# A change to a kernel

A Trainium2 kernel in raw Bass. Each change is traced through the code before it is run; then its result is given, and at the end why.

## The inputs

The reference program's inputs, by name, type and shape:

~~~text
L0_attn_a_x: float32 [4, 1024, 128]
L0_attn_a_w_in: float32 [128, 128]
L0_attn_a_w_x: float32 [128, 96]
L0_attn_a_w_dt: float32 [64, 128]
L0_attn_a_b_dt: float32 [128]
L0_attn_a_A_log: float32 [128, 16]
L0_attn_a_Dp: float32 [128]
L0_attn_b_w_in: float32 [128, 384]
L0_attn_b_b_in: float32 [384]
L0_attn_b_w_conv: float32 [384, 1, 3]
L0_attn_b_b_conv: float32 [384]
L0_attn_b_w1: float32 [3, 64]
L0_attn_b_b1: float32 [64]
L0_attn_b_w2: float32 [64, 64]
L0_attn_b_b2: float32 [64]
L0_attn_b_w3: float32 [64, 128]
L0_attn_b_filt_bias: float32 [128]
L0_attn_b_w_out: float32 [128, 128]
L0_attn_b_b_out: float32 [128]
L0_ffn_Wr: float32 [128, 8]
L0_ffn_br: float32 [8]
L0_ffn_W1: float32 [8, 128, 128]
L0_ffn_b1: float32 [8, 128]
L0_ffn_W2: float32 [8, 128, 128]
L0_ffn_b2: float32 [8, 128]
~~~

## The kernel

This version passes the check below. Parts that the changes do not touch are left out, as marked.

~~~python
from contextlib import ExitStack
import numpy as np
import concourse.bass as bass
from concourse import mybir
F32 = mybir.dt.float32
BF16 = mybir.dt.bfloat16
I32 = mybir.dt.int32
ALU = mybir.AluOpType
ACT = mybir.ActivationFunctionType
AX = mybir.AxisListType.X
P = 128
BATCH, SEQ, D = 4, 1024, 128
TOKENS = BATCH * SEQ
TILES = TOKENS // P
BT = SEQ // P
HALF = SEQ // 2
HT = HALF // P
# ... lines 18 to 21 left out
PARTS = 3
QUARTER = 32
QG = QUARTER // GROUP
EXPERTS = 8
CAP = TOKENS // EXPERTS
TAPS = 3
FW = 64
# ... lines 29 to 31 left out
NUMBER, FACTOR, SHIFT, GATE = D, D + 1, D + 2, D + 3
WIDE = D + 4
PREPARED = 16 * (2 * BATCH + 1)
C_ID, C_FLIP, C_TRI = 0, P, 2 * P
# ... lines 36 to 57 left out
CREDIT = 2 * GROUPS
class Plan:
    ENGINES = ("sync", "tensor", "vector", "scalar", "gpsimd")
    def __init__(self, nc, ctx, memory, tag=""):
        self.nc, self.ctx, self.memory = nc, ctx, memory
        self.stages = {e: [] for e in self.ENGINES}
        self.owned = {e: [] for e in self.ENGINES}
        self.passed = {e: self.dma_sem("passed_" + e + tag) for e in ("sync", "gpsimd")}
    def sb(self, name, shape, dt=F32):
        return self.memory.enter_context(self.nc.sbuf_tensor(name, shape, dt))
    def dma_sem(self, name):
        return self.ctx.enter_context(self.nc.semaphore(name))
# ... lines 70 to 73 left out
    def sems(self, owner, names):
        return [self.sem(owner, n) for n in names.split()]
# ... lines 76 to 90 left out
def need(eng, sem, count):
    eng.wait_ge(sem, count + CREDIT)
def alone(plan, eng, name):
    eng.sem_inc(plan.passed[name], 1)
def bank(ps, i, n=1):
    return ps[:, i * HALF:(i + n) * HALF]
def by_tile(a):
    return a.rearrange("p (i d) -> p i d", d=D)
def build(nc, t):
    with ExitStack() as ctx:
        ps = ctx.enter_context(nc.psum_tensor("ps", [P, 8 * HALF], F32))
        plan = Plan(nc, ctx, ctx)
        m = {"x": plan.sb("x", [P, TILES, WIDE]),
             "const": plan.sb("const", [P, C_END]),
# ... lines 105 to 111 left out
             "slots": [nc.dram_tensor(f"slots{i}", (2 * TOKENS, WIDE), F32).ap() for i in range(2)],
             "answers": nc.dram_tensor("answers", (2 * TOKENS, D), F32).ap(), "out": t["out"].rearrange("b s d -> (b s) d"),
             "steps": nc.dram_tensor("steps", (P, BATCH * PARTS * SEQ), BF16).ap(),
             "taps": nc.dram_tensor("taps", (1, 4 * P), F32).ap()}
# ... lines 116 to 129 left out
    x, const = m["x"], m["const"]
    sb = plan.sb
    ident = const[:, C_ID:C_ID + P]
# ... lines 133 to 143 left out
    stats, moments = sb("in_stats", [P, 2, HT, 6]), sb("in_moments", [P, 2, HT, 2])
# ... lines 145 to 154 left out
    weights_in, ident_in, consts_in, a_in = (plan.dma_sem(n) for n in ("weights_in", "ident_in", "consts_in", "a_in"))
# ... lines 156 to 443 left out
        def steps(b, q):
            need(pe, xt_ready, 2 * b + q + 1)
            need(pe, z_taken, 2 * b + q)
            if b + q == 0:
                need(pe, fold_done, 3)
            pe.matmul(bank(ps, 2), w_z[:, :], xn_t[:, q, :], start=True, stop=True).then_inc(z_psum, 1)
# ... lines 450 to 527 left out
    x, const, u_all = m["x"], m["const"], m["u"]
    inp, c_rows, sel, red, stack = m["inp"], m["c_rows"], m["sel"], m["red"], m["stack"]
    ident = const[:, C_ID:C_ID + P]
# ... lines 531 to 534 left out
    decay_ready, y_taken, x_added, weights, logits_taken = plan.sems("scalar", "decay_ready y_taken x_added weights logits_taken")
# ... lines 536 to 567 left out
        def logits(b, q):
            need(pe, y_taken, 2 * b + q + 1)
            for i in range(q * HT, (q + 1) * HT):
                last = pe.matmul(ps[:, 6 * HALF + i * EXPERTS:6 * HALF + (i + 1) * EXPERTS], y_t[:, i * P:(i + 1) * P], m["w_r"][:, :],
                                 start=True, stop=True)
            last.then_inc(row_logits, 1)
# ... lines 574 to 612 left out
        for at in range(GROUPS, GROUPS + LAST_SUM + 2):
# ... lines 614 to 680 left out
                    multiply(pool, prod_pool, b, u)
def router_memory(plan, m):
    for name, shape, dt in (
            ("logit", [P, BT, EXPERTS], F32), ("top", [P, BT], F32), ("below", [P, 2, BT, EXPERTS], F32),
# ... lines 685 to 696 stand in the diff
        m["c_" + name] = sb("c_" + name, shape)
def late_memory(plan, m, t):
    weights_memory(plan, m)
    sb = plan.sb
    for name, shape, dt in (
            ("rx_t", [P, 2, SEQ], F32),
            ("home", [P, EXPERTS, HT], I32), ("empty", [P, HT], F32), ("rows", [P, 4, HT, WIDE], F32), ("scaled", [P, 2, HALF], F32),
            ("rows_t", [P, 2, HALF], F32), ("hidden", [P, 2, HALF], F32), ("kept", [P, 2, HALF], F32), ("reply", [P, EXPERTS, HALF], F32)):
        m[name] = sb(name, shape, dt)
    m["weights_in"] = plan.dma_sem("e_weights_in")
# ... lines 707 to 713 stand in the diff
    sp.dma_start(rows.rearrange("(i p) d -> p i d", p=P), m["x"][:, b * BT:(b + 1) * BT, 0:D]).then_inc(m["stored"][layer], 16)
def statistics(dve, m, use, b, first=0, tiles=BT):
    to = bass.ds(b * BT + first, tiles)
    for i in range(tiles):
        dve.bn_stats(m["stats"][:, first + i, :], m["x"][:, b * BT + first + i, 0:D])
    dve.drain()
    for i in range(tiles):
        dve.bn_aggr(m["moments"][:, first + i, :], m["stats"][:, first + i, :])
    dve.drain()
    dve.tensor_scalar(m["spread"][:, use, to], m["moments"][:, first:first + tiles, 1], EPS, None, ALU.add)
    return dve.tensor_scalar(m["neg_mean"][:, use, to], m["moments"][:, first:first + tiles, 0], -1.0, None, ALU.mult)
def inverse_deviations(act, m, use, to):
    act.activation(m["rstd"][:, use, to], m["spread"][:, use, to], ACT.Ln)
    act.drain()
    return act.activation(m["rstd"][:, use, to], m["rstd"][:, use, to], ACT.Exp, scale=-0.5)
class Router:
    LOGITS = 6
    def __init__(self, plan, ps, m, tr):
        self.plan, self.ps, self.m, self.tr = plan, ps, m, tr
        self.moments = plan.sem("vector", "r_moments")
        self.exp, self.row_rstd = plan.sems("scalar", "r_exp r_row_rstd")
        self.logit_psum, self.count_psum = plan.sems("tensor", "r_logit_psum r_count_psum")
        self.logit_read, self.below, self.hot, self.placed = plan.sems("vector", "r_logit_read r_below r_hot r_placed")
        self.put_done = [plan.dma_sem(f"put{n}") for n in range(2 * BATCH)]
# ... lines 738 to 743 left out
    def statistics(self, dve, n):
        if n < BATCH:
            dve.wait_ge(self.m["x_added"], 2 * n + 2 + CREDIT)
        statistics(dve, self.m, self.use(n), n % BATCH).then_inc(self.moments, 1)
    def row_deviations(self, act, n):
        b = n % BATCH
        act.wait_ge(self.moments, n + 1 + CREDIT)
        inverse_deviations(act, self.m, self.use(n), slice(b * BT, (b + 1) * BT)).then_inc(self.row_rstd, 1)
    def transpose(self, pe, n, ready=None, count=0):
        b = n % BATCH
        self.tr.transpose(pe, "r", n, self.m["x"][:, b * BT:(b + 1) * BT, 0:D], ready, count)
    def copy(self, act, n):
        need(act, self.logit_psum, n - BATCH - 1)
        self.tr.copy(act, "r", n, self.m["rx_t"][:, n % 2, :])
    def logits(self, pe, n):
# ... lines 759 to 789 left out
        dve.tensor_reduce(m["first"][:, q, :], m["ranked"][:, :, :], AX, ALU.max)
        dve.drain()
        need(dve, self.count_psum, n - 1)
        dve.tensor_tensor(m["onehot"][:, q, :, :], wide(m["first"][:, q, :]), rank, ALU.is_equal).then_inc(self.hot, 1)
# ... lines 794 to 799 left out
    def probabilities(self, act, n):
        need(act, self.below, n + 1)
        need(act, self.placed, n - 1)
        act.activation(self.m["prob"][:, n % 2, :, :], self.m["below"][:, n % 2, :, :], ACT.Exp).then_inc(self.exp, 1)
    def count(self, pe, n):
        m, q, at = self.m, n % 2, self.counts(n) * HALF
# ... lines 806 to 816 left out
        tiles = slice(b * BT, (b + 1) * BT)
# ... lines 818 to 820 left out
        dve.tensor_reduce(m["total"][:, :], m["prob"][:, q, :, :], AX, ALU.add)
# ... lines 822 to 828 left out
        dve.tensor_reduce(m["pos"][:, :], m["cum"][:, :, :], AX, ALU.add)
# ... lines 830 to 838 left out
        dve.tensor_tensor(m["put"][:, b, :], m["offset"][:, :], token, ALU.add).then_inc(self.placed, 1)
    def scatter(self, pool, n):
        m, b = self.m, n % BATCH
        need(pool, self.placed, n + 1)
        for i in range(BT):
            pool.indirect_dma_start(out=m["slots"][n // BATCH], out_offset=bass.IndirectOffsetOnAxis(m["put"][:, b, i:i + 1], 0),
                                    in_=m["x"][:, b * BT + i, :], in_offset=None).then_inc(self.put_done[n], 16)
class Transposer:
    def __init__(self, plan, ps, m, order):
        self.ps, self.m, self.order = ps, m, order
        self.full, self.left = plan.sem("tensor", "tr_full"), plan.sem("scalar", "tr_left")
    def at(self, who, n):
        return 2 * (self.order.index((who, n)) + 1) if n >= 0 else 0
    def transpose(self, pe, who, n, src, ready=None, count=0, by=0, halves=(0, 1)):
        at, first = self.at(who, n), halves[0] * HT
        for i in range(first, (halves[-1] + 1) * HT):
# ... lines 855 to 858 left out
            last = pe.transpose(self.ps[:, i * P:(i + 1) * P], src[:, i, :], self.m["const"][:, C_ID:C_ID + P])
            if i % HT == HT - 1:
                last.then_inc(self.full, 1)
    def copy(self, act, who, n, dst, halves=(0, 1)):
        at = self.at(who, n)
        for h in halves:
            need(act, self.full, at - 1 + h)
            act.copy(dst[:, h * HALF:(h + 1) * HALF], bank(self.ps, h)).then_inc(self.left, 1)
    def need_copy(self, pe, who, n, h=1):
        need(pe, self.left, self.at(who, n) - 1 + h)
class Experts:
    ROWS, HIDDEN, REPLY = 0, 2, 4
    TILE_BANKS = (0, 1, 6, 7)
    BUFFERS = 4
    EARLY = 3
    def __init__(self, plan, ps, m, router):
        self.plan, self.ps, self.m, self.router = plan, ps, m, router
        self.rows_psum, self.hidden_psum, self.reply_psum = plan.sems("tensor", "e_rows_psum e_hidden_psum e_reply_psum")
        self.rows_t, self.hidden, self.act_scaled = plan.sems("scalar", "e_rows_t e_hidden e_act_scaled")
        self.scaled, self.reply = plan.sems("vector", "e_scaled e_reply")
# ... lines 879 to 885 left out
    def mark(self, n, j=HT - 1):
        if n < 0:
            return 0
        layer, e = divmod(n, EXPERTS)
        return layer * (HT + EXPERTS - 1) + (j + 1 if e == 0 else HT + e)
    def by_vector(self, n, j=HT - 1):
        layer, e = divmod(n, EXPERTS)
        return layer * (HT + self.EARLY - 1) + (j + 1 if e == 0 else HT + e)
    def by_scalar(self, n):
        if n < 0:
            return 0
        layer, e = divmod(n, EXPERTS)
        return layer * (EXPERTS - self.EARLY) + max(0, e - self.EARLY + 1)
    def tiles(self, n, j=HT - 1):
        return n * HT + j + 1 if n >= 0 else 0
    def former(self, n):
# ... lines 902 to 908 stand in the diff
            need(sp, self.reply, self.tiles(n - self.BUFFERS))
            need(sp, self.act_scaled, self.by_scalar(n - self.BUFFERS))
            sp.dma_start(m["rows"][:, n % self.BUFFERS, :, :].rearrange("p j d -> p (j d)"),
# ... lines 912 to 915 left out
    def keep_reply(self, sp, e):
        need(sp, self.reply, self.tiles(e))
        sp.dma_start(self.m["answers"][e * CAP:(e + 1) * CAP, :].rearrange("(p j) d -> p (j d)", p=P),
                     self.m["reply"][:, e, :]).then_inc(self.kept_back, 16)
    def keep_last(self, sp):
        for e in range(EXPERTS - self.BUFFERS, EXPERTS):
# ... lines 922 to 929 stand in the diff
                                    in_offset=bass.IndirectOffsetOnAxis(m["put"][:, b, i:i + 1], 0)).then_inc(self.got[b][h], 16)
    def tensor(self, pe, layer):
# ... lines 932 to 938 stand in the diff
            at = self.TILE_BANKS[j] * HALF
            pe.transpose(ps[:, at:at + P], m["scaled"][:, 0, j * D:(j + 1) * D], ident).then_inc(self.rows_psum, 1)
        def first_tile(j):
            pe.wait_ge(self.rows_t, self.mark(begin, j) + CREDIT)
# ... lines 943 to 946 left out
        def second_tile(j):
            pe.wait_ge(self.hidden, self.mark(begin, j) + CREDIT)
# ... lines 949 to 952 left out
        def transpose(e):
# ... lines 954 to 960 left out
            for j in range(HT):
                last = pe.transpose(ps[:, at + j * P:at + (j + 1) * P], m["scaled"][:, e % 2, j * D:(j + 1) * D], ident)
            last.then_inc(self.rows_psum, 1)
        def first(e):
            n = begin + e
            need(pe, self.rows_t, self.mark(n))
            need(pe, self.hidden, self.mark(self.former(n)))
            pe.matmul(bank(ps, self.HIDDEN + e % 2), m["w1"][:, e, :], m["rows_t"][:, e % 2, :], start=True,
                      stop=True).then_inc(self.hidden_psum, 1)
        def second(e):
# ... lines 971 to 974 left out
            for j in range(HT):
                last = pe.matmul(ps[:, at + j * D:at + (j + 1) * D], m["hidden"][:, e % 2, j * P:(j + 1) * P],
# ... lines 977 to 990 left out
        for e in range(2, EXPERTS):
            first(e)
            if e + 1 < EXPERTS:
                transpose(e + 1)
            second(e)
# ... lines 996 to 1002 stand in the diff
            at = self.TILE_BANKS[j] * HALF
            act.copy(m["rows_t"][:, 0, j * P:(j + 1) * P], ps[:, at:at + P]).then_inc(self.rows_t, 1)
        def hide_tile(j):
            act.wait_ge(self.hidden_psum, self.mark(begin, j) + CREDIT)
            need(act, self.reply_psum, self.mark(begin - 2))
            at = (self.HIDDEN + j % 2) * HALF
            act.activation(m["hidden"][:, 0, j * P:(j + 1) * P], ps[:, at:at + P], ACT.Relu, bias=m["b1"][:, 0:1]).then_inc(self.hidden, 1)
        def scale(e):
            n = begin + e
            rows = m["rows"][:, n % self.BUFFERS, :, :]
            act.wait_ge(*self.arrived(n))
            need(act, self.rows_psum, self.mark(n - 2))
            for j in range(HT):
                last = act.activation(m["scaled"][:, e % 2, j * D:(j + 1) * D], rows[:, j, 0:D], ACT.Identity,
                                      scale=rows[:, j, FACTOR:FACTOR + 1], bias=rows[:, j, SHIFT:SHIFT + 1])
            last.then_inc(self.act_scaled, 1)
        def turn(e):
            n = begin + e
            need(act, self.rows_psum, self.mark(n))
            need(act, self.hidden_psum, self.mark(n - 2))
            act.copy(m["rows_t"][:, e % 2, :], bank(ps, self.ROWS + e % 2)).then_inc(self.rows_t, 1)
        def hide(e):
# ... lines 1025 to 1027 left out
            act.activation(m["hidden"][:, e % 2, :], bank(ps, self.HIDDEN + e % 2), ACT.Relu,
                           bias=m["b1"][:, e:e + 1]).then_inc(self.hidden, 1)
# ... lines 1030 to 1038 left out
        for e in range(2, EXPERTS):
            hide(e)
            if e + 1 < EXPERTS:
                turn(e + 1)
            if e + 2 < EXPERTS:
                scale(e + 2)
# ... lines 1045 to 1051 stand in the diff
            dve.wait_ge(*self.arrived(n))
            need(dve, self.rows_psum, self.mark(n - 2))
            for j in range(HT):
                last = dve.tensor_scalar(m["scaled"][:, e % 2, j * D:(j + 1) * D], rows[:, j, 0:D], rows[:, j, FACTOR:FACTOR + 1],
                                         rows[:, j, SHIFT:SHIFT + 1], ALU.mult, ALU.add)
                if e == 0 or j == HT - 1:
                    last.then_inc(self.scaled, 1)
        def keep(e):
            dve.wait_ge(*self.arrived(begin + e))
            rows = rows_of(e)
# ... lines 1062 to 1069 left out
        def answer(e):
            n, rows = begin + e, rows_of(e)
# ... lines 1072 to 1077 left out
                dve.scalar_tensor_tensor(out=m["reply"][:, e, j * D:(j + 1) * D], in0=ps[:, at:at + D],
                                         scalar=rows[:, j, GATE:GATE + 1], in1=m["kept"][:, e % 2, j * D:(j + 1) * D],
                                         op0=ALU.mult, op1=ALU.add).then_inc(self.reply, 1)
# ... lines 1081 to 1089 left out
    def send(self, pool):
        m = self.m
        pool.wait_ge(m["stored"][1], 16 * BATCH)
        for e in range(EXPERTS):
            for j in range(HT):
                pool.wait_ge(self.reply, self.tiles(EXPERTS + e, j) + CREDIT)
# ... lines 1096 to 1103 stand in the diff
        sb = plan.sb
        self.w_in, self.w_out, self.b_in, self.b_tap, self.w_tap, self.w1, self.w2, self.w3, self.b1, self.b2, self.b_out, self.filt_bias, self.row = (
            m["c_" + name] for name in ("w_in", "w_out", "b_in", "b_tap", "w_tap", "w1", "w2", "w3", "b1", "b2", "b_out", "filt_bias", "row"))
        self.time0, self.col = sb("time0", [TAPS, 1]), sb("mlp_col", [FW, 2, 4])
# ... lines 1108 to 1111 left out
        self.weights_in, self.taps_out, self.taps_in = plan.dma_sem("c_weights_in"), plan.dma_sem("taps_out"), plan.dma_sem("taps_in")
        self.cleared, self.v_done, self.biased = plan.sems("gpsimd", "c_cleared c_v c_biased")
        self.mlp_psum, self.flip_psum, self.u_psum, self.y_psum, self.o_psum = plan.sems(
            "tensor", "c_mlp_psum c_flip_psum c_u_psum c_y_psum c_o_psum")
        self.mlp_exp, self.row_abs, self.toep_done, self.rstd, self.normal, self.u_done, self.s_first = plan.sems(
            "scalar", "c_mlp_exp c_row_abs c_toep c_rstd c_normal c_u c_s_first")
        self.mlp, self.moments, self.first_normal, self.shifted, self.s_done, self.y_read, self.z_done, self.x_done = plan.sems(
            "vector", "c_mlp c_moments c_first_normal c_shifted c_s c_y_read c_z c_x")
# ... lines 1120 to 1125 left out
    def stream(self, b, s, h):
        return 4 * b + 2 * h + s + 1 if b >= 0 else 0
    def load(self, sp):
# ... lines 1129 to 1137 left out
        for dst, src in loads:
            sp.dma_start(dst, src).then_inc(self.weights_in, 16)
    def filter_sync(self, sp):
        taps = self.m["taps"]
        need(sp, self.mlp, 5)
        sp.dma_start(taps[:, P - 1:2 * P - 1], self.row[:, 2, :]).then_inc(self.taps_out, 16)
        sp.wait_ge(self.taps_out, 16)
        shifted = bass.AP(tensor=taps.tensor, offset=taps.offset, ap=[[1, P], [1, 2 * P]])
        sp.dma_start(self.flipped[:, :], shifted).then_inc(self.taps_in, 16)
# ... lines 1147 to 1171 stand in the diff
        need(act, self.flip_psum, 1)
        act.copy(self.toep[:, :], self.ps[:, 5 * HALF:5 * HALF + 2 * P]).then_inc(self.toep_done, 1)
    def filter_vector(self, dve):
        dve.wait_ge(self.weights_in, self.n_weights)
# ... lines 1176 to 1182 stand in the diff
            dve.reciprocal(c(2), c(1))
            dve.drain()
# ... lines 1185 to 1198 stand in the diff
        first = b * BT + at // P
        inverse_deviations(act, self.m, 1, slice(first, first + n // P)).then_inc(self.rstd, 1)
    def normalize_first(self, dve, h):
        m = self.m
        dve.wait_ge(self.rstd, self.once(0, h) + CREDIT)
        for i in range(h * HT, (h + 1) * HT):
            dve.tensor_scalar(self.xn[:, 0, i * D:(i + 1) * D], m["x"][:, i, 0:D], m["neg_mean"][:, 1, i:i + 1],
                              m["rstd"][:, 1, i:i + 1], ALU.add, ALU.mult).then_inc(self.first_normal, 1)
    def shift(self, dve, b):
        m, tiles = self.m, slice(b * BT, (b + 1) * BT)
        dve.wait_ge(self.rstd, self.once(b) + CREDIT)
        dve.tensor_tensor(m["shift"][:, 1, tiles], m["neg_mean"][:, 1, tiles], m["rstd"][:, 1, tiles], ALU.mult).then_inc(self.shifted, 1)
    def normalize(self, act, b):
# ... lines 1212 to 1214 left out
        for i in range(BT):
            tile = b * BT + i
            act.activation(self.xn[:, b % 2, i * D:(i + 1) * D], self.m["x"][:, tile, 0:D], ACT.Identity,
                           scale=self.m["rstd"][:, 1, tile:tile + 1], bias=self.m["shift"][:, 1, tile:tile + 1]).then_inc(self.normal, 1)
    def transpose_first(self, pe, h):
        self.tr.transpose(pe, "c", 0, by_tile(self.xn[:, 0, :]), self.first_normal, 1, 1, (h,))
    def transpose(self, pe, b):
        self.tr.transpose(pe, "c", b, by_tile(self.xn[:, b % 2, :]), self.normal, (b - 1) * BT + 1, 1)
    def copy(self, act, b, halves=(0, 1)):
        need(act, self.u_psum, self.stream(b - 2, 1, 1))
        self.tr.copy(act, "c", b, self.xt[:, b % 2, :], halves)
    def streams(self, pe, b, h):
        self.tr.need_copy(pe, "c", b, h)
        for s in range(2):
            need(pe, self.u_done, self.stream(b, s, h) - 2)
            pe.matmul(bank(self.ps, self.U + s), self.w_in[:, s, :], self.xt[:, b % 2, h * HALF:(h + 1) * HALF],
                      start=True, stop=True).then_inc(self.u_psum, 1)
    def take_streams(self, act, b, h):
        q = b % 2
        for s in range(2):
            need(act, self.u_psum, self.stream(b, s, h))
            need(act, self.s_done, self.twice(b - 2, s))
            act.activation(self.u[:, q, s, self.PAD + h * HALF:self.PAD + (h + 1) * HALF], bank(self.ps, self.U + s), ACT.Identity,
                           bias=self.b_in[:, 2 * s:2 * s + 1]).then_inc(self.u_done, 1)
    def first_tap(self, act, b, part=0):
        q = b % 2
        h, at, n = self.parts(b)[part]
# ... lines 1242 to 1246 left out
    def taps(self, dve, b, part=0):
        q = b % 2
        h, at, n = self.parts(b)[part]
# ... lines 1250 to 1260 left out
    def product(self, pool, b, part=0):
        q = b % 2
        need(pool, self.y_read, b - 1)
        h, at, n = self.parts(b)[part]
        pool.wait_ge(self.s_done, self.twice(b, 1, h if b == 0 else 1) + CREDIT)
        pool.tensor_tensor(self.v[:, q, at:at + n], self.s[:, q, 1, at:at + n], self.s[:, q, 0, at:at + n], ALU.mult).then_inc(self.v_done, 1)
# ... lines 1267 to 1275 left out
    def v_transpose(self, pe, b, halves=(0, 1)):
        self.tr.transpose(pe, "v", b, by_tile(self.v[:, b % 2, :]), self.v_done, self.once(b, halves[-1]), 0, halves)
    def v_copy(self, act, b):
        need(act, self.y_psum, b - 1)
        self.tr.copy(act, "v", b, self.vt[:, b % 2, :])
    def long_conv(self, pe, b, halves=(0, 1)):
        need(pe, self.toep_done, 1)
        need(pe, self.x_done, b)
        for h in halves:
            self.tr.need_copy(pe, "v", b, h)
            first = h * HT
            steps = [(first, 2), (first + 2, 2), (first + 1, 2), (first + HT - 1, 1)] + ([(first - 1, 0)] if h else [])
            for j, tiles in steps:
                y0, t0, n = (j, 0, tiles) if tiles else (j + 1, 1, 1)
                last = pe.matmul(self.ps[:, self.Y * HALF + y0 * P:self.Y * HALF + (y0 + n) * P],
# ... lines 1291 to 1294 left out
    def gate_y(self, dve, b):
# ... lines 1296 to 1302 left out
        dve.tensor_tensor(self.z[:, q, :], self.z[:, q, :], self.s[:, q, 0, :], ALU.mult).then_inc(self.z_done, 1)
    def output(self, pe, b):
        need(pe, self.z_done, b + 1)
        for i in range(BT):
            last = pe.matmul(self.ps[:, self.OUT * HALF + i * D:self.OUT * HALF + (i + 1) * D], self.z[:, b % 2, i * P:(i + 1) * P],
                             self.w_out[:, :], start=True, stop=True)
        last.then_inc(self.o_psum, 1)
    def add(self, dve, b):
        x = self.m["x"][:, b * BT:(b + 1) * BT, 0:D]
        need(dve, self.o_psum, b + 1)
        need(dve, self.biased, b + 1)
        dve.tensor_tensor(x, x, by_tile(bank(self.ps, self.OUT, 2)), ALU.add).then_inc(self.x_done, 1)
# ... lines 1315 to 1332 stand in the diff
        experts.sync(sp, 0)
        experts.keep_last(sp)
        for b in range(BATCH):
# ... lines 1336 to 1338 left out
        sp.wait_ge(m["stored"][1], 16 * BATCH)
        sp.wait_ge(experts.sent, experts.all_sent)
    @plan.on("tensor")
    def _(pe):
# ... lines 1343 to 1352 stand in the diff
        def streams(b):
            for h in range(2):
                conv.streams(pe, b, h)
        def convolve(b):
            conv.v_transpose(pe, b)
            conv.long_conv(pe, b)
# ... lines 1359 to 1382 stand in the diff
        conv.output(pe, 2)
        router.count(pe, second(1))
        conv.v_transpose(pe, 3)
# ... lines 1386 to 1393 left out
    @plan.on("scalar")
    def _(act):
        router.row_deviations(act, 0)
# ... lines 1397 to 1422 stand in the diff
        conv.deviations(act, 2)
        conv.first_tap(act, 1)
        conv.normalize(act, 2)
        conv.copy(act, 2)
        conv.take_streams(act, 2, 0)
        conv.deviations(act, 3)
        conv.take_streams(act, 2, 1)
# ... lines 1430 to 1440 stand in the diff
        router.copy(act, second(1))
        router.row_deviations(act, second(1))
        router.probabilities(act, second(1))
        conv.v_copy(act, 3)
# ... lines 1445 to 1452 left out
    def _(dve):
        dve.tensor_scalar(m["x"][:, :, NUMBER], m["const"][:, C_TOKEN:C_TOKEN + TILES], 1.0 - TOKENS, None, ALU.add)
        dve.wait_ge(m["router_in"], 16 * 2)
        for b in range(BATCH):
            router.statistics(dve, b)
            if b == 0:
# ... lines 1459 to 1490 stand in the diff
        router.choose(dve, second(1))
        conv.add(dve, 2)
        router.place(dve, second(1))
# ... lines 1494 to 1498 left out
        router.statistics(dve, second(3))
        routed(3)
        experts.vector(dve, 1)
# ... lines 1502 to 1527 stand in the diff
        experts.send(pool)
def kernel(**inputs):
    import concourse.bacc as bacc
# ... lines 1531 to 1548 left out
~~~

## The check

Each version is built for the chip and then run in the instruction-level simulator with its race detector on. The run must end, and the outputs must be finite and agree with the reference within bounds. A version can fail by a data race, a semaphore race, a deadlock, NaN or inf, wrong values, a read of memory that it has not written, or a refusal by the build. The simulator fills memory that was never written with NaN and refuses most reads of bytes that still belong to an earlier tile. The race detector takes semaphore waits and drains, with what follows from them, as order. Queue order serves between TensorE's matmuls and transposes, except in the row-tile case below; on another engine it does not order a compute instruction's write after an earlier compute instruction's read, whatever the distance. It also counts as data races, when nothing orders them, two engines on one PSUM bank and 32-partition quadrant, reads included; two matmuls from different row tiles of one tiling mode into one bank and quadrant; and two Pool instructions in which different Q7 cores both read or both write the same 16 partitions, the cores being counted from each operand's start partition. A wait on an engine's compute instruction covers its earlier compute instructions. Most reads of SBUF or PSUM bytes last written under another tensor's name are refused, padding included.

## Change 1, to the kernel above

~~~diff
--- before.py
+++ after.py
@@ -685,12 +685,12 @@
             ("prob", [P, 2, BT, EXPERTS], F32), ("ranked", [P, BT, EXPERTS], F32), ("first", [P, 2, BT], F32),
             ("onehot", [P, 2, BT, EXPERTS], BF16), ("own", [P, EXPERTS], F32), ("prior", [P, 2, EXPERTS], BF16),
             ("total", [P, BT], F32), ("cum", [P, BT, EXPERTS], F32), ("pos", [P, BT], F32), ("offset", [P, BT], F32),
-            ("put", [P, BATCH, BT], I32), ("row_logit", [P, BATCH, BT * EXPERTS], F32)):
+            ("hot", [P, BT, EXPERTS], F32), ("put", [P, BATCH, BT], I32), ("row_logit", [P, BATCH, BT * EXPERTS], F32)):
         m[name] = plan.sb(name, shape, dt)
 def weights_memory(plan, m):
     sb = plan.sb
-    begin = [sb("w1", [P, EXPERTS, D]), sb("w2", [P, EXPERTS, D]), sb("b1", [P, EXPERTS]), sb("b2", [P, EXPERTS * D])]
-    m["w1"], m["w2"], m["b1"], m["b2"] = begin
+    begin = [sb("w1", [P, EXPERTS, D]), sb("w2", [P, EXPERTS, D]), sb("b1", [P, EXPERTS]), sb("b2", [P, EXPERTS * D]), sb("b2_rows", [EXPERTS, D])]
+    m["w1"], m["w2"], m["b1"], m["b2"], m["b2_rows"] = begin
     for name, shape in (("w_in", [P, 2, D]), ("w_out", [P, D]), ("b_in", [P, 3]), ("b_tap", [P, 3]), ("w_tap", [P, 2, TAPS]), ("w1", [TAPS, FW]),
                         ("w2", [FW, FW]), ("w3", [FW, D]), ("b1", [FW, 1]), ("b2", [FW, 1]), ("b_out", [P, D]), ("filt_bias", [P, 1]),
                         ("row", [1, 3, D])):
@@ -707,7 +707,7 @@
     m["stored"] = [plan.dma_sem(f"stored{layer}") for layer in range(2)]
 def load_weights(sp, m, t):
     for dst, src in ((m["w1"][:, :, :], t["f_W1"].rearrange("e d f -> d e f")), (m["w2"][:, :, :], t["f_W2"].rearrange("e d f -> d e f")),
-                     (m["b1"][:, :], t["f_b1_t"]), (m["b2"][:, :], t["f_b2"].rearrange("(o e) d -> o (e d)", o=1).broadcast_to([P, EXPERTS * D]))):
+                     (m["b1"][:, :], t["f_b1_t"]), (m["b2_rows"][:, :], t["f_b2"]), (m["b2"][:, :], t["f_b2"].rearrange("(o e) d -> o (e d)", o=1).broadcast_to([P, EXPERTS * D]))):
         sp.dma_start(dst, src).then_inc(m["weights_in"], 16)
 def store_rows(sp, m, layer, b):
     rows = m["out"][b * SEQ:(b + 1) * SEQ, :] if layer else m["answers"][TOKENS + b * SEQ:TOKENS + (b + 1) * SEQ, :]
@@ -902,7 +902,7 @@
         return n - 1 if n % EXPERTS == 1 else n - 2
     def sync(self, sp, layer):
         m = self.m
-        for b in range(BATCH):
+        for b in range(layer == 0, BATCH):
             sp.wait_ge(*self.router.scattered(layer * BATCH + b))
         for e in range(EXPERTS):
             n = layer * EXPERTS + e
@@ -922,8 +922,8 @@
             self.keep_reply(sp, e)
     def gather(self, pool, b, h):
         m = self.m
-        if (b, h) == (0, 0):
-            pool.wait_ge(m["stored"][0], 16 * BATCH)
+        if (b, h) == (1, 0):
+            pool.wait_ge(m["stored"][0], 16 * (BATCH - 1))
             pool.wait_ge(self.kept_back, 16 * EXPERTS)
         for i in range(h * HT, (h + 1) * HT):
             pool.indirect_dma_start(out=m["x"][:, b * BT + i, 0:D], out_offset=None, in_=m["answers"],
@@ -932,7 +932,7 @@
         m, ps, ident = self.m, self.ps, self.m["const"][:, C_ID:C_ID + P]
         begin = layer * EXPERTS
         if layer == 0:
-            pe.wait_ge(m["weights_in"], 16 * 4)
+            pe.wait_ge(m["weights_in"], 16 * 5)
         def turn_tile(j):
             pe.wait_ge(self.scaled, self.by_vector(begin, j) + CREDIT)
             need(pe, self.rows_t, self.mark(begin - 1))
@@ -996,7 +996,7 @@
     def scalar(self, act, layer):
         m, ps, begin = self.m, self.ps, layer * EXPERTS
         if layer == 0:
-            act.wait_ge(m["weights_in"], 16 * 4)
+            act.wait_ge(m["weights_in"], 16 * 5)
         def copy_tile(j):
             act.wait_ge(self.rows_psum, self.mark(begin, j) + CREDIT)
             need(act, self.hidden_psum, self.mark(begin - 2))
@@ -1045,7 +1045,7 @@
     def vector(self, dve, layer):
         m, ps, begin = self.m, self.ps, layer * EXPERTS
         if layer == 0:
-            dve.wait_ge(m["weights_in"], 16 * 4)
+            dve.wait_ge(m["weights_in"], 16 * 5)
         rows_of = lambda e: m["rows"][:, (begin + e) % self.BUFFERS, :, :]
         def scale(e):
             n, rows = begin + e, rows_of(e)
@@ -1096,8 +1096,110 @@
                 pool.indirect_dma_start(out=m["out"], out_offset=bass.IndirectOffsetOnAxis(m["home"][:, e, j:j + 1], 0),
                                         in_=m["reply"][:, e, j * D:(j + 1) * D], in_offset=None, bounds_check=TOKENS - 1,
                                         oob_is_err=False).then_inc(self.sent, 16)
+class Dense:
+    LOW = 2.0 ** 100
+    HOT, TURN, HIDDEN, BACK = (1, 2), 3, 3, 6
+    SUM = (1, 5)
+    STEPS = 2 * EXPERTS
+    def __init__(self, plan, ps, m, router):
+        self.ps, self.m, self.router = ps, m, router
+        sb = plan.sb
+        self.rows, self.rows_t, self.hidden, self.sum = sb("d_rows", [P, SEQ]), sb("d_rows_t", [P, SEQ]), sb("d_hidden", [P, 2, HALF]), sb("d_sum", [P, SEQ])
+        self.hot_t, self.not_t = sb("d_hot_t", [EXPERTS, SEQ]), sb("d_not_t", [EXPERTS, SEQ], BF16)
+        self.pick, self.minus = sb("d_pick", [EXPERTS, EXPERTS, P], BF16), sb("d_minus", [P, 1])
+        self.hot_psum, self.rows_psum, self.pre_psum, self.added, self.back_psum = plan.sems(
+            "tensor", "d_hot_psum d_rows_psum d_pre_psum d_added d_back_psum")
+        self.normal, self.turned, self.marked, self.passed, self.taken = plan.sems("scalar", "d_normal d_turned d_marked d_passed d_taken")
+        self.hot, self.picked, self.done = plan.sems("vector", "d_hot d_picked d_done")
+    def mark(self, dve):
+        m = self.m
+        dve.tensor_scalar(m["total"][:, :], m["pos"][:, :], float(CAP), None, ALU.is_lt)
+        dve.drain()
+        dve.tensor_tensor(m["hot"][:, :, :], m["onehot"][:, 0, :, :], m["total"][:, :].rearrange("p (i o) -> p i o", o=1).broadcast_to([P, BT, EXPERTS]),
+                          ALU.mult).then_inc(self.hot, 1)
+    def prepare(self, dve):
+        ident = self.m["const"][0:EXPERTS, C_ID:C_ID + EXPERTS].rearrange("p (e o) -> p e o", o=1).broadcast_to([EXPERTS, EXPERTS, P])
+        dve.wait_ge(self.m["x_added"], 2 * BATCH + CREDIT)
+        dve.memset(self.minus[:, :], -1.0)
+        dve.tensor_scalar(self.pick[:, :, :], ident, self.LOW, None, ALU.mult).then_inc(self.picked, 1)
+    def finish(self, dve, h):
+        x = self.m["x"]
+        dve.wait_ge(self.back_psum, h + 1 + CREDIT)
+        for i in range(HT):
+            tile, at = h * HT + i, (self.BACK + h) * HALF + i * D
+            last = dve.scalar_tensor_tensor(out=x[:, tile, 0:D], in0=self.ps[:, at:at + D], scalar=x[:, tile, GATE:GATE + 1], in1=x[:, tile, 0:D],
+                                            op0=ALU.mult, op1=ALU.add)
+        last.then_inc(self.done, 1)
+        dve.drain()
+    def normalize(self, act):
+        x = self.m["x"]
+        act.wait_ge(self.router.placed, 1 + CREDIT)
+        for i in range(BT):
+            act.activation(self.rows[:, i * D:(i + 1) * D], x[:, i, 0:D], ACT.Identity, scale=x[:, i, FACTOR:FACTOR + 1],
+                           bias=x[:, i, SHIFT:SHIFT + 1]).then_inc(self.normal, 1)
+    def turn(self, act):
+        for h in range(2):
+            act.wait_ge(self.rows_psum, h + 1 + CREDIT)
+            act.copy(self.rows_t[:, h * HALF:(h + 1) * HALF], bank(self.ps, self.TURN + h)).then_inc(self.turned, 1)
+    def take_marks(self, act):
+        act.wait_ge(self.hot_psum, 1 + CREDIT)
+        act.wait_ge(self.picked, 1 + CREDIT)
+        for h in range(2):
+            src, half = self.ps[0:EXPERTS, self.HOT[h] * HALF:(self.HOT[h] + 1) * HALF], slice(h * HALF, (h + 1) * HALF)
+            act.copy(self.hot_t[:, half], src)
+            act.activation(self.not_t[:, half], src, ACT.Identity, bias=self.minus[0:EXPERTS, 0:1]).then_inc(self.marked, 1)
+    def rectify(self, act, steps):
+        for s in steps:
+            e = s % EXPERTS
+            act.wait_ge(self.pre_psum, s + 1 + CREDIT)
+            need(act, self.added, s - 1)
+            act.activation(self.hidden[:, s % 2, :], bank(self.ps, self.HIDDEN + s % 2), ACT.Relu, bias=self.m["b1"][:, e:e + 1]).then_inc(self.passed, 1)
+    def take_sum(self, act, h):
+        act.wait_ge(self.added, (h + 1) * EXPERTS + CREDIT)
+        act.copy(self.sum[:, h * HALF:(h + 1) * HALF], bank(self.ps, self.SUM[h])).then_inc(self.taken, 1)
+    def turn_marks(self, pe):
+        pe.wait_ge(self.hot, 1 + CREDIT)
+        for i in range(BT):
+            at = self.HOT[i // HT] * HALF + i % HT * P
+            last = pe.transpose(self.ps[0:EXPERTS, at:at + P], self.m["hot"][:, i, :], self.m["const"][:, C_ID:C_ID + P])
+        last.then_inc(self.hot_psum, 1)
+    def turn_rows(self, pe):
+        for i in range(BT):
+            pe.wait_ge(self.normal, i + 1 + CREDIT)
+            at = (self.TURN + i // HT) * HALF + i % HT * P
+            last = pe.transpose(self.ps[:, at:at + P], self.rows[:, i * D:(i + 1) * D], self.m["const"][:, C_ID:C_ID + P])
+            if i % HT == HT - 1:
+                last.then_inc(self.rows_psum, 1)
+    def first(self, pe, s):
+        h, e = divmod(s, EXPERTS)
+        half, at = slice(h * HALF, (h + 1) * HALF), bank(self.ps, self.HIDDEN + s % 2)
+        if s < 2:
+            pe.wait_ge(self.turned, 2 + CREDIT)
+        need(pe, self.passed, s - 1)
+        pe.matmul(at, self.m["w1"][:, e, :], self.rows_t[:, half], start=True, stop=False)
+        if s == 0:
+            pe.wait_ge(self.marked, 2 + CREDIT)
+        pe.matmul(at, self.pick[:, e, :], self.not_t[:, half], start=False, stop=True).then_inc(self.pre_psum, 1)
+        if e == 0:
+            pe.matmul(bank(self.ps, self.SUM[h]), self.m["b2_rows"][:, :], self.hot_t[:, half], start=True, stop=False)
+    def second(self, pe, s):
+        h, e = divmod(s, EXPERTS)
+        pe.wait_ge(self.passed, s + 1 + CREDIT)
+        pe.matmul(bank(self.ps, self.SUM[h]), self.m["w2"][:, e, :], self.hidden[:, s % 2, :], start=False, stop=e == EXPERTS - 1).then_inc(self.added, 1)
+    def steps(self, pe, begin, end):
+        for s in range(begin, end):
+            if s + 1 < self.STEPS:
+                self.first(pe, s + 1)
+            self.second(pe, s)
+    def turn_back(self, pe, h):
+        pe.wait_ge(self.taken, h + 1 + CREDIT)
+        for i in range(HT):
+            at = (self.BACK + h) * HALF + i * D
+            last = pe.transpose(self.ps[:, at:at + D], self.sum[:, h * HALF + i * P:h * HALF + (i + 1) * P], self.m["const"][:, C_ID:C_ID + P])
+        last.then_inc(self.back_psum, 1)
 class Conv:
     U, Y, OUT = 2, 4, 4
+    FILTER = 2
     PAD = TAPS - 1
     def __init__(self, plan, ps, m, t, tr, got):
         self.plan, self.ps, self.m, self.t, self.tr, self.got = plan, ps, m, t, tr, got
@@ -1147,25 +1249,30 @@
     def clear(self, pool):
         pool.memset(self.time0[:, :], 0.0)
         pool.memset(self.u[:, :, :, 0:self.PAD], 0.0).then_inc(self.cleared, 1)
-    def filter_tensor(self, pe):
-        at = lambda i: slice((2 + i) * HALF, (2 + i) * HALF + 1)
+    def filter_at(self, layer):
+        return slice(self.FILTER * HALF + layer, self.FILTER * HALF + layer + 1)
+    def filter_begin(self, pe):
         pe.wait_ge(self.weights_in, self.n_weights)
         need(pe, self.cleared, 1)
-        pe.matmul(self.ps[0:FW, at(0)], self.w1[:, :], self.time0[:, :], start=True, stop=True).then_inc(self.mlp_psum, 1)
+        pe.matmul(self.ps[0:FW, self.filter_at(0)], self.w1[:, :], self.time0[:, :], start=True, stop=True).then_inc(self.mlp_psum, 1)
+    def filter_middle(self, pe):
         need(pe, self.mlp, 2)
-        pe.matmul(self.ps[0:FW, at(1)], self.w2[:, :], self.col[:, 0, 3:4], start=True, stop=True).then_inc(self.mlp_psum, 1)
+        pe.matmul(self.ps[0:FW, self.filter_at(1)], self.w2[:, :], self.col[:, 0, 3:4], start=True, stop=True).then_inc(self.mlp_psum, 1)
+    def filter_end(self, pe):
         need(pe, self.mlp, 4)
-        pe.matmul(self.ps[0:1, 4 * HALF:4 * HALF + D], self.col[:, 1, 3:4], self.w3[:, :], start=True, stop=True).then_inc(self.mlp_psum, 1)
+        pe.matmul(self.ps[0:1, self.FILTER * HALF + D:self.FILTER * HALF + 2 * D], self.col[:, 1, 3:4], self.w3[:, :], start=True,
+                  stop=True).then_inc(self.mlp_psum, 1)
     def toeplitz_tensor(self, pe):
         pe.wait_ge(self.taps_in, 16)
         pe.matmul(self.ps[:, 5 * HALF:5 * HALF + 2 * P], self.m["const"][:, C_FLIP:C_FLIP + P], self.flipped[:, :], start=True,
                   stop=True).then_inc(self.flip_psum, 1)
-    def filter_scalar(self, act):
+    def filter_abs(self, act):
         act.wait_ge(self.weights_in, self.n_weights)
         act.activation(self.row[:, 1, :], self.row[:, 0, :], ACT.Abs).then_inc(self.row_abs, 1)
-        for layer in range(2):
-            need(act, self.mlp, 2 * layer + 1)
-            act.activation(self.col[:, layer, 1:2], self.col[:, layer, 0:1], ACT.Exp, scale=-1.0).then_inc(self.mlp_exp, 1)
+    def filter_exp(self, act, layer):
+        need(act, self.mlp, 2 * layer + 1)
+        act.activation(self.col[:, layer, 1:2], self.col[:, layer, 0:1], ACT.Exp, scale=-1.0).then_inc(self.mlp_exp, 1)
+    def filter_decay(self, act):
         need(act, self.row_abs, 1)
         act.activation(self.row[:, 1, :], self.row[:, 1, :], ACT.Exp, scale=-0.0).then_inc(self.mlp_exp, 1)
     def toeplitz_scalar(self, act):
@@ -1176,7 +1283,7 @@
         for layer, bias in ((0, self.b1), (1, self.b2)):
             c = lambda i: self.col[:, layer, i:i + 1]
             need(dve, self.mlp_psum, layer + 1)
-            dve.tensor_tensor(c(0), self.ps[0:FW, (2 + layer) * HALF:(2 + layer) * HALF + 1], bias[:, :], ALU.add).then_inc(self.mlp, 1)
+            dve.tensor_tensor(c(0), self.ps[0:FW, self.filter_at(layer)], bias[:, :], ALU.add).then_inc(self.mlp, 1)
             need(dve, self.mlp_exp, layer + 1)
             dve.tensor_scalar(c(1), c(1), 1.0, None, ALU.add)
             dve.drain()
@@ -1185,14 +1292,15 @@
             dve.tensor_tensor(c(3), c(0), c(2), ALU.mult).then_inc(self.mlp, 1)
         need(dve, self.mlp_exp, 3)
         need(dve, self.mlp_psum, 3)
-        dve.tensor_tensor(self.row[:, 2, :], self.ps[0:1, 4 * HALF:4 * HALF + D], self.row[:, 1, :], ALU.mult).then_inc(self.mlp, 1)
+        dve.tensor_tensor(self.row[:, 2, :], self.ps[0:1, self.FILTER * HALF + D:self.FILTER * HALF + 2 * D], self.row[:, 1, :], ALU.mult).then_inc(self.mlp, 1)
     def statistics(self, dve, b):
         for h, at, n in self.parts(b):
-            for half in ((h,) if b == 0 else (0, 1)):
+            for half in (0, 1):
                 dve.wait_ge(self.got[b][half], 16 * HT)
             statistics(dve, self.m, 1, b, at // P, n // P).then_inc(self.moments, 1)
-            if b == 0:
-                self.normalize_first(dve, h)
+    def first_statistics(self, dve, h):
+        statistics(dve, self.m, 1, 0, h * HT, HT).then_inc(self.moments, 1)
+        self.normalize_first(dve, h)
     def deviations(self, act, b, h=1):
         _, at, n = self.parts(b)[h if b == 0 else 0]
         act.wait_ge(self.moments, self.once(b, h) + CREDIT)
@@ -1315,18 +1423,19 @@
         dve.drain()
 def mixtures_and_conv(plan, ps, m, t):
     late_memory(plan, m, t)
-    order = [("c", 0), ("v", 0), ("c", 1), ("c", 2), ("v", 1), ("r", BATCH), ("c", 3), ("v", 2), ("r", BATCH + 1), ("v", 3),
+    order = [("c", 0), ("v", 0), ("r", BATCH), ("c", 1), ("c", 2), ("v", 1), ("c", 3), ("v", 2), ("r", BATCH + 1), ("v", 3),
              ("r", BATCH + 2), ("r", BATCH + 3)]
     tr = Transposer(plan, ps, m, order)
     router = Router(plan, ps, m, tr)
     experts = Experts(plan, ps, m, router)
     conv = Conv(plan, ps, m, t, tr, experts.got)
+    dense = Dense(plan, ps, m, router)
     second = lambda b: BATCH + b
     @plan.on("sync")
     def _(sp):
         load_weights(sp, m, t)
         conv.load(sp)
-        for b in range(BATCH):
+        for b in range(1, BATCH):
             need(sp, m["x_added"], 2 * b + 2)
             store_rows(sp, m, 0, b)
         conv.filter_sync(sp)
@@ -1343,10 +1452,32 @@
         router.count(pe, 0)
         m["tail"]["logits"]()
         m["tail"]["back"]()
-        for b in range(1, BATCH):
-            router.count(pe, b)
-        conv.filter_tensor(pe)
+        dense.turn_marks(pe)
+        dense.turn_rows(pe)
+        router.count(pe, 1)
+        pe.wait_ge(m["weights_in"], 16 * 5)
+        dense.first(pe, 0)
+        dense.steps(pe, 0, 4)
+        conv.filter_begin(pe)
+        dense.steps(pe, 4, 6)
+        router.count(pe, 2)
+        dense.steps(pe, 6, 8)
+        conv.filter_middle(pe)
+        need(pe, m["x_added"], 2 * BATCH)
+        dense.turn_back(pe, 0)
+        dense.steps(pe, 8, 10)
+        conv.filter_end(pe)
+        dense.steps(pe, 10, 16)
+        router.count(pe, 3)
+        dense.turn_back(pe, 1)
+        conv.transpose_first(pe, 0)
+        conv.streams(pe, 0, 0)
         conv.toeplitz_tensor(pe)
+        conv.transpose_first(pe, 1)
+        conv.streams(pe, 0, 1)
+        need(pe, conv.u_done, conv.stream(0, 1, 1))
+        need(pe, conv.toep_done, 1)
+        pe.wait_ge(dense.done, 2 + CREDIT)
         experts.tensor(pe, 0)
         def normal_rows(b):
             conv.transpose(pe, b)
@@ -1359,24 +1490,17 @@
         def route(b):
             router.transpose(pe, second(b), conv.x_done, b + 1)
             router.logits(pe, second(b))
-        for h in range(2):
-            conv.transpose_first(pe, h)
-            conv.streams(pe, 0, h)
-        for h in range(2):
-            conv.v_transpose(pe, 0, (h,))
-            conv.long_conv(pe, 0, (h,))
+        convolve(0)
+        conv.output(pe, 0)
+        route(0)
         normal_rows(1)
+        router.count(pe, second(0))
         streams(1)
-        conv.output(pe, 0)
         normal_rows(2)
         streams(2)
         convolve(1)
-        router.transpose(pe, second(0), conv.x_done, 1)
         normal_rows(3)
-        router.logits(pe, second(0))
-        conv.streams(pe, 3, 0)
-        router.count(pe, second(0))
-        conv.streams(pe, 3, 1)
+        streams(3)
         conv.output(pe, 1)
         convolve(2)
         route(1)
@@ -1397,26 +1521,45 @@
         m["tail"]["take_sums"]()
         router.probabilities(act, 0)
         m["tail"]["take_logits"]()
+        dense.normalize(act)
         router.row_deviations(act, 1)
+        dense.turn(act)
+        router.probabilities(act, 1)
         m["tail"]["take_rows"]()
-        router.probabilities(act, 1)
-        for b in range(2, BATCH):
-            router.row_deviations(act, b)
-            router.probabilities(act, b)
-        conv.filter_scalar(act)
-        conv.toeplitz_scalar(act)
-        experts.scalar(act, 0)
+        dense.take_marks(act)
+        act.wait_ge(m["weights_in"], 16 * 5)
+        dense.rectify(act, range(0, 4))
+        router.row_deviations(act, 2)
+        conv.filter_abs(act)
+        dense.rectify(act, range(4, 6))
+        router.probabilities(act, 2)
+        dense.rectify(act, range(6, 8))
+        dense.take_sum(act, 0)
+        conv.filter_exp(act, 0)
+        dense.rectify(act, range(8, 9))
+        conv.filter_exp(act, 1)
+        conv.filter_decay(act)
+        dense.rectify(act, range(9, 13))
+        router.row_deviations(act, 3)
+        dense.rectify(act, range(13, 16))
+        router.probabilities(act, 3)
+        dense.take_sum(act, 1)
         conv.deviations(act, 0, 0)
         conv.copy(act, 0, (0,))
+        conv.toeplitz_scalar(act)
         conv.deviations(act, 0, 1)
         conv.take_streams(act, 0, 0)
         conv.first_tap(act, 0, 0)
         conv.copy(act, 0, (1,))
         conv.take_streams(act, 0, 1)
         conv.first_tap(act, 0, 1)
+        experts.scalar(act, 0)
+        conv.v_copy(act, 0)
+        router.copy(act, second(0))
+        router.row_deviations(act, second(0))
         conv.deviations(act, 1)
-        conv.v_copy(act, 0)
         conv.normalize(act, 1)
+        router.probabilities(act, second(0))
         conv.copy(act, 1)
         conv.take_streams(act, 1, 0)
         conv.take_streams(act, 1, 1)
@@ -1430,11 +1573,8 @@
         conv.first_tap(act, 2)
         conv.v_copy(act, 1)
         conv.normalize(act, 3)
-        router.row_deviations(act, second(0))
-        router.copy(act, second(0))
         conv.copy(act, 3)
         conv.take_streams(act, 3, 0)
-        router.probabilities(act, second(0))
         conv.take_streams(act, 3, 1)
         conv.first_tap(act, 3)
         conv.v_copy(act, 2)
@@ -1459,32 +1599,38 @@
                 dve.memset(m["prior"][:, :, :], 0.0)
             router.choose(dve, b)
             router.place(dve, b)
+            if b == 0:
+                dense.mark(dve)
+            if b == 1:
+                dense.prepare(dve)
+            if b == 2:
+                conv.filter_vector(dve)
         need(dve, router.count_psum, BATCH)
         dve.memset(m["prior"][:, 0, :], 0.0)
-        conv.filter_vector(dve)
+        for h in range(2):
+            dense.finish(dve, h)
+            conv.first_statistics(dve, h)
+        conv.taps(dve, 0, 0)
+        conv.taps(dve, 0, 1)
         experts.vector(dve, 0)
-        conv.statistics(dve, 0)
-        conv.taps(dve, 0, 0)
-        conv.statistics(dve, 1)
-        conv.taps(dve, 0, 1)
-        conv.shift(dve, 1)
-        conv.gate_y(dve, 0)
-        conv.statistics(dve, 2)
-        conv.shift(dve, 2)
-        conv.taps(dve, 1)
         def added(b):
             conv.add(dve, b)
             router.statistics(dve, second(b))
         def routed(b):
             router.choose(dve, second(b))
             router.place(dve, second(b))
-        conv.add(dve, 0)
+        conv.gate_y(dve, 0)
+        added(0)
+        conv.statistics(dve, 1)
+        conv.shift(dve, 1)
+        routed(0)
+        conv.statistics(dve, 2)
+        conv.shift(dve, 2)
+        conv.taps(dve, 1)
         conv.statistics(dve, 3)
-        router.statistics(dve, second(0))
         conv.shift(dve, 3)
         conv.taps(dve, 2)
         conv.gate_y(dve, 1)
-        routed(0)
         added(1)
         conv.taps(dve, 3)
         conv.gate_y(dve, 2)
@@ -1502,26 +1648,23 @@
     @plan.on("gpsimd")
     def _(pool):
         pool.wait_ge(m["prepared"], PREPARED)
-        router.scatter(pool, 0)
         need(pool, m["x_added"], 2 * BATCH)
         conv.clear(pool)
         for b in range(1, BATCH):
             router.scatter(pool, b)
-        for b, h in ((0, 0), (0, 1), (1, 0), (1, 1)):
+        conv.product(pool, 0, 0)
+        conv.product(pool, 0, 1)
+        conv.bias(pool, 0)
+        for b, h in ((1, 0), (1, 1), (2, 0), (2, 1)):
             experts.gather(pool, b, h)
-        conv.product(pool, 0, 0)
-        experts.gather(pool, 2, 0)
-        conv.product(pool, 0, 1)
-        experts.gather(pool, 2, 1)
-        conv.bias(pool, 0)
-        experts.gather(pool, 3, 0)
-        experts.gather(pool, 3, 1)
+        router.scatter(pool, second(0))
+        for h in range(2):
+            experts.gather(pool, 3, h)
         conv.product(pool, 1)
         conv.bias(pool, 1)
         conv.bias(pool, 2)
         conv.product(pool, 2)
         conv.bias(pool, 3)
-        router.scatter(pool, second(0))
         conv.product(pool, 3)
         for b in range(1, BATCH):
             router.scatter(pool, second(b))
~~~

### Trace

1. Hunks in order.
   - `router_memory`: adds `hot` [P, BT, EXPERTS].
   - `weights_memory` and `load_weights`: add `b2_rows` [8, 128] and a fifth DMA on `weights_in`.
   - `Experts.sync`: the scattered wait begins at batch 1 in layer 0.
   - `gather`: the guard moves to (1, 0), with `stored[0]` at 48.
   - Three waits go from `16 * 4` to `16 * 5`.
   - New class `Dense`: banks HOT 1, 2; TURN and HIDDEN 3, 4; SUM 1, 5; BACK 6, 7; 13 semaphores, 10 SBUF tensors.
   - `Conv`: the filter MLP moves into bank 2 and is split into stages; `statistics` loses its batch 0 branch.
   - Order lists of all five engines: batch 0 goes through `Dense`; conv of batch 0 up to its taps runs before `experts.*(0)`; router of second(0) moves earlier.

2. Weights. `load_weights` now issues 5 DMAs of 16, so 80 means all have landed. PE, ACT and DVE wait for 80. `b2_rows` is read by PE in `first` after `pe.wait_ge(m["weights_in"], 16 * 5)`. ACT waits for it before `rectify` reads `b1`. Closed.

3. Batch 0 leaves the slot path. `range(layer == 0, BATCH)` is 1, 2, 3 in layer 0 and 0..3 in layer 1. `scatter(pool, 0)` is gone and so is its wait. Stores run for b = 1, 2, 3, so `stored[0]` reaches 48 = `16 * (BATCH - 1)`. Would an expert read slots that batch 0 no longer fills? The pool waits `m["prepared"]` for 9 DMAs before any scatter; the filling itself is left out, so no fault is shown. `got[0]` is not incremented any more, and the printed users of `got` start at batch 1: `first_statistics` has no such wait. Closed as far as printed.

4. Dense mathematics. `mark` multiplies `onehot` by `pos < CAP`. `not_t` is hot - 1, in {-1, 0}, and `pick` holds 2^100 on row e, so an unselected token has -2^100 added and Relu gives 0. Zero and 2^100 fit BF16. `b2_rows` times `hot_t` adds the bias of the selected expert only. `finish` adds gate times sum to `x`; a dropped token keeps `x`. Values look right.

5. Dense PSUM groups. Step s uses bank 3 + s % 2: first matmul `start=True, stop=False`, second `start=False`. The next use of that bank is s + 2, after `need(pe, self.passed, s - 1)` in terms of its own s; for s = 2 that is passed >= 1. SUM[0] opens in bank 1 at s = 0 after `marked` 2, so the HOT reads in banks 1 and 2 are done. SUM[1] opens in bank 5 at s = 8. Each SUM bank holds one open group, so no other `start` clears its bits. `hidden[:, s % 2]` is rewritten only after `added` >= s - 1. For s = 15: passed 14, added 14; no cycle. Closed.

6. Filter in bank 2. Columns 0, 1 and 128..255 do not meet. PE writes the second column after `mlp` 2, which follows the DVE read of the first. `filter_end` waits for `mlp` 4. DVE runs `filter_vector` after `place(2)`. PE issues `filter_begin` after `count(1)`, and `count(2)` stands before `filter_middle`, so DVE can pass `place(2)`. ACT gives `filter_exp(0)` after `take_sum(0)`, `filter_exp(1)` after step 8. PE reaches step 8 with `need(pe, m["x_added"], 2 * BATCH)` only in front. No cycle visible. Closed.

7. Dense to conv. `transpose_first(0)` waits on `first_normal`, a DVE increment after `finish(0)`. Bank 1 was read by `take_sum(0)`, before `taken` 1. Bank 2 is free after `filter_vector`, which stands earlier on DVE. Flip in bank 5 comes after `turn_back(1)`, which waited `taken` 2. Before `experts.tensor(pe, 0)` PE waits `u_done` 4 (stream(0, 1, 1) = 4), `toep_done` 1 and `dense.done` 2. These release banks 0..3, 5 and 6, 7. Bank 4 was last read by ACT in `rectify`, before. Entry to the experts is covered.

8. Transposer order. PE issues c0, v0, r4, c1, c2, v1, c3, v2, r5, v3, matching the new list. ACT copies in that order too. Closed.

9. Exit from the experts. Banks 4 and 5 are `REPLY = 4` for replies by `second(e)`, and also `Y, OUT = 4, 4`. DVE reads the reply from PSUM in `answer(e)`: `in0=ps[:, at:at + D]` with `.then_inc(self.reply, 1)`. The exact `at` is left out, but the constants give 4 and 5, by `e % 2` for `answer(6)` and `answer(7)`. In the earlier order PE ran `transpose_first` after the experts, and it waits `first_normal`, given by DVE after `experts.vector(dve, 0)`. That covered every `answer`. Now `first_statistics`, `taps(0, 0)` and `taps(0, 1)` come before `experts.vector(dve, 0)`. What holds `convolve(0)` behind `answer(6)` and `answer(7)`?

10. PE after `second(7)`: `conv.v_transpose(pe, 0)` waits for `self.v_done`. The pool gives this from `product(pool, 0, ...)`, whose wait is `s_done`, set by the two `taps` calls that precede the experts on DVE. So `v_done` is met without any `answer`. The four left-out lines of `transpose` sit between parameters that name `ready`, `count` and the transposer's own banks 0 and 1.

11. Then `long_conv(pe, 0)`. `toep_done` >= 1 is old. `need(pe, self.x_done, b)` with b = 0 asks for nothing new. `need_copy(pe, "v", b, h)` waits on `left`, given by ACT in `v_copy(act, 0)`. That copy waits on `need(act, self.y_psum, b - 1)`, trivial, and on PE's own `full`. ACT reached it after `experts.scalar(act, 0)`.

12. Could the last ACT or PE instructions of the experts carry a DVE order? ACT's `turn(7)` waits `rows_psum` and `hidden_psum`, both from PE. `hide(7)` waits for PSUM of PE; its three setup lines are left out, and the data it needs come from PE. PE's `first(7)` waits on `rows_t` and `hidden`, both of ACT. The scaling of experts 3..7 is ACT's, so `scaled` from DVE stops at expert 2. Loads of rows for expert 7 wait on `reply` only up to tiles(3). `second(7)` may wait on earlier replies in its left-out lines, but it cannot wait on `answer(7)`, which consumes its own output.

13. Hence for h = 1 `long_conv` writes tiles 4..7 of Y, columns 5 * HALF up to 6 * HALF, bank 5, with partitions over all quadrants. DVE's four reads in `answer(7)` take the same bank. No printed semaphore leads from `reply` 7 to this matmul. For h = 0 the bank is 4, where `answer(6)` can be open as well. The Trainium skill's page on PSUM says that two engines on one bank and quadrant at once raise `PSUM_COLLISION`, and that the hardware does not arbitrate. The write would also destroy reply data not yet read.

14. Other places. `Dense` adds roughly 24 KiB per partition; the total cannot be formed. ACT's `dense.normalize` writes `d_rows` while `m["tail"]["take_rows"]` is still ahead, and whether those bytes alias an earlier phase is left out. `gate_y(0)` follows `experts.vector` on DVE and waits on Y, with no effect on step 13. Layer 1 ends with the experts, so the same hole does not recur there.

15. Forecast: the dense path itself closes, and the deadlock suspicions close. What remains is the removed order between the last `answer` reads in banks 4 and 5 and `long_conv(0)`. The detector judges by order, not by timing, so it should be reported on every schedule. Left-out memory lines are the smaller doubt. A data race on a PSUM bank is expected first.

Verdict before the run: it fails with a data race (chance of passing: 14 in 100).

### Result

The version failed with a data race.

~~~text
PsumBankConflict: PSUM bank conflict (core 0): PE WRITE(ps) and the earlier DVE READ(ps) both use PSUM bank 4, partitions 0-31, and nothing orders them: the earlier instruction is DVE instruction #479 and engine PE is only synchronized with DVE instructions through #471.
Prior Instruction I-2672 : DVE TensorScalarPtr out=[dt.float32@reply_set+3456:[[4096, 128], [1, 128]]] in=[dt.float32@ps_set+2432:[[4096, 128], [1, 128]], dt.float32@rows_set+1583:[[2112, 128], [1, 1]], dt.float32@kept_set+384:[[1024, 128], [1, 128]]] op0=AluOpType.mult reverse0=False op1=AluOpType.add reverse1=False apply_transpose=False is_tensor_scalar_addr=False is_scalar_tensor_tensor=True is_tensor_tensor_scan=False negate_second_output=False  update:S[e_reply]++1
Current Instruction I-1313 :  PE Matmult wait:S[tr_left]>=35 out=[dt.float32@ps_set+2048:[[4096, 128], [1, 256]]] in=[dt.float32@toep_set:[[256, 128], [1, 256]], dt.float32@c_vt_set:[[2048, 128], [1, 128]]] start_tensor_calc=True stop_tensor_calc=False tile_size=(128, 128) tile_position=(0, 0) 
~~~

## Trying a fix

Steps 9 to 13 found it. The DVE read at `ps_set+2432` is 4 * 512 + 384, and `reply_set+3456` is 6 * 512 + 384: `answer(6)`, j = 3, bank 4. PE's write at `ps_set+2048`, behind `S[tr_left]>=35`, opens `long_conv(0)`. A repair must place every layer 0 reply before it; 32 counts also cover bank 5.

~~~diff
--- before.py
+++ after.py
@@ -1491,4 +1491,5 @@
             router.transpose(pe, second(b), conv.x_done, b + 1)
             router.logits(pe, second(b))
+        need(pe, experts.reply, experts.tiles(EXPERTS - 1))
         convolve(0)
         conv.output(pe, 0)
~~~

`tiles(7)` is 7 * 4 + 4 = 32, one count per `answer` tile of layer 0, and `need` adds the credit. DVE can give all 32 from PE work issued before the wait, so no cycle is visible; layer 1 increments come later on DVE. Expert banks other than 4 and 5 return through ACT waits. The risk is a second fault hidden in the reordered router, in `bias`, or in left-out lines. Chance of passing: 77 in 100.

The patched version passed the check.

The run confirms that the check passes with the wait in place; the patched version was not run on a chip. The patch cures the fault. It gives up the overlap of `convolve(0)` with the last answers, and by waiting for all 32 before half 0 it holds the bank 4 matmuls behind `answer(7)` too. So "must place every layer 0 reply before it" is too strict: half 0 needs the 28 counts up to `answer(6)`, and only half 1, in bank 5, needs all 32. The try's remark on the other expert banks rests partly on left-out tile code.

## Why change 1 failed

The Trainium skill's PSUM page gives the deciding rule: two engines may not use one bank and quadrant at once, and only software can order them. Before the change `transpose_first` stood after `experts.tensor(pe, 0)` and waited for `first_normal`, given only after `experts.vector(dve, 0)`. A chip would be harmed where the accesses overlap: status 1004, wrong reads, and unread replies that the matmul could overwrite.

The trace in hindsight. The forecast was right. Steps 9 to 13 decided it; step 13 led with bank 5 and `answer(7)`, and the message reports its other case.

Step 1 is false in "10 SBUF tensors": `Dense` makes 8. Step 6 is false in "PE reaches step 8 with `need(pe, m["x_added"], 2 * BATCH)` only in front": `steps(pe, 6, 8)` already issues `first(pe, 8)` before that wait, and `second(pe, 8)` also has `filter_middle` and `turn_back(pe, 0)` ahead.

Steps 3, 9, 10, 12 and 14 lean on left-out lines. The first result settles step 12's doubt: whatever `second(7)` waits for does not reach the end of `answer(6)`. The trace named no second fault, and the patched version met none in the check.

To carry over. When a change moves a stage of one engine ahead of a block, list what the semaphores of that stage used to prove to engines running after the block, and check that each PSUM bank or buffer that both uses share is still ordered after the block's last reader, by a wait or an explicit drain, or by what follows from one.
